# A change to a kernel

A Trainium2 kernel in raw Bass. Each change is traced through the code before it is run; then its result is given, and at the end why.

## The inputs

From the reference program:

~~~python
kernel_name = 'mk_perceiver_d2_seqx_r8_e2c65c'
~~~

The reference program's inputs, by name, type and shape:

~~~text
x: float32 [4, 128, 128]
ctx_1024: float32 [4, 2048, 128]
L0_xattn_Wq: float32 [128, 128]
L0_xattn_bq: float32 [128]
L0_xattn_Wk: float32 [128, 128]
L0_xattn_bk: float32 [128]
L0_xattn_Wv: float32 [128, 128]
L0_xattn_bv: float32 [128]
L0_xattn_Wo: float32 [128, 128]
L0_xattn_bo: float32 [128]
L0_attn_W_in: float32 [128, 512]
L0_attn_conv_w: float32 [256, 1, 4]
L0_attn_conv_b: float32 [256]
L0_attn_W_x: float32 [256, 40]
L0_attn_W_dt: float32 [8, 256]
L0_attn_b_dt: float32 [256]
L0_attn_A_log: float32 [256, 16]
L0_attn_D: float32 [256]
L0_attn_W_out: float32 [256, 128]
L0_ffn_w_gate: float32 [512, 128]
L0_ffn_w_up: float32 [512, 128]
L0_ffn_w_down: float32 [128, 512]
L1_xattn_Wg: float32 [128, 128]
L1_xattn_bg: float32 [128]
L1_xattn_Wo: float32 [128, 128]
L1_xattn_bo: float32 [128]
L1_attn_w_qkv: float32 [384, 128]
L1_attn_w_proj: float32 [128, 128]
L1_attn_b_proj: float32 [128]
L1_attn_rel_bias_table: float32 [32, 16]
L1_ffn_W1: float32 [512, 128]
L1_ffn_b1: float32 [512]
L1_ffn_W2: float32 [128, 512]
L1_ffn_b2: float32 [128]
~~~

## The kernel

This version passes the check below. Parts that the changes do not touch are left out, as marked.

~~~python
from contextlib import ExitStack
import concourse.bass as bass
from concourse import mybir
ALU = mybir.AluOpType
ACT = mybir.ActivationFunctionType
F32 = mybir.dt.float32
BF16 = mybir.dt.bfloat16
AX = mybir.AxisListType.X
P = 128
NB = 4
D = 128
T = NB * P
NH, HD = 16, 8
HG = 4
NG = NH // HG
KEYS = 2048
NC = KEYS // P
DH = 2
NS = 16
DTR = 8
CONV = 4
INNER = 512
IC = INNER // P
NDA = 4
NBUCKET = 32
EPS = 1e-5
REGION = 15104
HIGHEST = 3.4e38
ROUND = 12582912.0
# ... lines 30 to 38 stand in the diff
        ("wqkvT", 3 * D), ("w_projT", D), ("bias_table", NH), ("bias_hot", 2 * P)]
ROWS = ["bo0", "bo1", "b_proj", "b2"]
LAG = 2
VALUES, SCALE, PROJECT, ADD, RSTD, NORM = 6, 7, 7, 8, 8, 9
# ... lines 43 to 46 left out
    b = (t - stage) // NG
    return b if (t - stage) % NG == 0 and 0 <= b < NB else None
def by_hand(t, stage):
    b = due(t, stage)
# ... lines 51 to 56 stand in the diff
EARLIER = NB - 1
CONV_BANKS = [(4, 7), (0, 5)]
GATE_BANKS = (2, 3)
LAST_GATE_BANK = 1
def places(fields):
    at, out = 0, {}
# ... lines 63 to 66 left out
def two_layers(nc, early, cols, late, rows, ctx_T, taps, ctx, out):
    st = ExitStack()
    with st:
        def sb(name, shape, dt=F32):
            return st.enter_context(nc.sbuf_tensor(name, shape, dt))
        def sem(name):
            return st.enter_context(nc.semaphore(name))
        ea, n_early = places(EARLY)
        co, n_cols = places(COLS)
        la, n_late = places(LATE)
        early_sb = sb("early_sb", [P, n_early])
        cols_sb = sb("cols_sb", [P, n_cols])
        late_sb = sb("late_sb", [P, n_late])
        rows_sb = sb("rows_sb", [P, len(ROWS), D])
        def E(name):
            return early_sb[:, ea[name][0]:ea[name][1]]
        def C(name, i=0, n=1):
            return cols_sb[:, co[name][0] + i:co[name][0] + i + n]
        def L(name):
            return late_sb[:, la[name][0]:la[name][1]]
        def row(name):
            return rows_sb[:, ROWS.index(name), :]
        ident = E("ident")
        ctx_T_sb = sb("ctx_T_sb", [P, NB, NC, P])
        ctx_sb = sb("ctx_sb", [P, NB, NC, D])
        bias_vec = sb("bias_vec", [NH, 2 * P])
        REL = 2 * P - 1
        bias_dram = nc.dram_tensor("bias_scratch", (NH, P * (REL + 2)), F32)
        X = [E("x").rearrange("p (b d) -> p b d", b=NB)]
        X += [sb(f"x{i}", [P, NB, D])[:, :, :] for i in range(1, 7)]
        xb = sb("xb", [P, NB, D])
# ... lines 98 to 101 left out
        xn = sb("xn", [P, NB, D])
        xn_T = sb("xn_T", [P, T])
        ones = sb("ones", [P, P])
# ... lines 105 to 111 stand in the diff
        k_T = sb("k_T", [P, T])
        v_heads = sb("v_heads", [P, NB, HG, NG, HG, HD])
        neg_max = sb("neg_max", [P, 4, HG])
# ... lines 115 to 121 left out
        def turn(branch, shape, dt=F32, at=None):
            size = 1
            for n in shape:
                size *= n
            words = size if dt == F32 else size // 2
            at = used.get(branch, 0) if at is None else at
            used[branch] = at + words
            assert used[branch] <= REGION, (branch, used[branch])
            flat = region[:, at:at + words]
            if dt != F32:
                flat = flat.bitcast(dt)
            if len(shape) == 1:
                return flat
            names = "abcdef"[:len(shape)]
            return flat.rearrange(f"p ({' '.join(names)}) -> p {' '.join(names)}", **dict(zip(names, shape)))
        decay = turn("ssm", [NDA, T])
# ... lines 138 to 144 stand in the diff
        loop_at = used["ssm"]
        w_tap = turn("ssm", [CONV, DH * P])
# ... lines 147 to 155 stand in the diff
        y2 = turn("ssm", [DH, T])
        du_T = turn("ssm", [NB, DH, P])
        du_B = turn("ssm", [2, NB, DH, P])
# ... lines 159 to 165 stand in the diff
        w_tmp = sb("w_tmp", [P, INNER])
        w_abs = w_tmp
# ... lines 168 to 174 stand in the diff
        q_step = sb("q_step", [P, NB])
        q_inv = sb("q_inv", [P, NB])
        q_mul = sb("q_mul", [P, NB])
# ... lines 178 to 185 stand in the diff
        h_step = sb("h_step", [P, NB])
        h_inv = sb("h_inv", [P, NB])
        h_mul = sb("h_mul", [P, NB])
        h_out = sb("h_out", [P, NB])
        h_rnd = turn("swiglu_rest", [NB, INNER])
        hq = turn("swiglu_rest", [NB, INNER], BF16)
        hq_T = turn("swiglu_rest", [NB, IC, P], BF16)
        neg_biased = turn("self", [3, HG, P])
# ... lines 194 to 199 left out
        sums = sb("sums", [P, NB])
        inv = sb("inv", [P, NB])
        p2 = turn("gated", [2, 4, 512])
        p2_T = turn("gated", [4, 4, P])
        mix_T = turn("gated", [2, P])
        g_T = turn("gated", [T])
        rel_bias = turn("gated", [NH, P])
# ... lines 207 to 212 left out
        t1 = turn("mlp", [T])
        t2 = turn("mlp", [T])
        h_T = turn("mlp", [IC, T])
        h_r1 = turn("mlp", [IC, T])
        h_r2 = turn("mlp", [IC, T])
# ... lines 218 to 224 stand in the diff
            if n < 5:
                return c_region[:, n - 2, :]
            if n < 8:
                return (xn_T[:, :], k_T[:, :], xb[:, :, :].rearrange("p b d -> p (b d)"))[n - 5]
            if n < 12:
                return diff[:, n - 8].rearrange("p h k -> p (h k)")
            return X[n - 9].rearrange("p b d -> p (b d)")
        def c_full(n):
            n0, n1 = C_GROUPS[c_group(n)]
            return 16 * (n1 - n0)
        def c_group(n):
            return next(i for i, (n0, n1) in enumerate(C_GROUPS) if n0 <= n < n1)
        def drives_before(k):
            return k - DH * sum(n < k // DH for n in BY_PE)
# ... lines 239 to 249 left out
        def down_at(b):
            return (bank[0][:, 0:D], bank[7][:, 0:D], bank[7][:, 3 * P:4 * P], bank[6][:, 3 * P:4 * P])[b]
# ... lines 252 to 262 left out
        def v_slot(j):
            return (j + HG // 2) % HG
        names = """taps_in early_in cols_in cols_rest_in k_bias v_bias_ps v_bias late_in rows_in bias_out bias_in stored consts ones_set eps_set act_step dve_step
# ... lines 266 to 272 stand in the diff
        S = {n: sem("s_" + n) for n in names}
# ... lines 274 to 279 stand in the diff
        block = st.enter_context(nc.Block())
# ... lines 281 to 305 stand in the diff
            sp_.dma_start(skewed, bias_vec[:, None, 0:REL].to_broadcast([NH, P, REL])).then_inc(S["bias_out"], 16)
            sp_.wait_ge(S["bias_out"], 16)
            sp_.wait_ge(S["x_ready"], 3 * NB)
            by_query = bass.AP(bias_dram, P - 1, [[REL + 1, P], [P * (REL + 2), NH], [1, P]])
            sp_.dma_start(rel_bias[:, :, :], by_query).then_inc(S["bias_in"], 16)
            for b in (0, 2):
                sp_.wait_ge(S["x_ready"], 5 * NB + b + 1)
                sp_.dma_start(out[b], X[6][:, b, :]).then_inc(S["stored"], 16)
            sp_.wait_ge(S["stored"], 16 * NB)
        @block.gpsimd
        def _(pool):
            steps = [0]
            def link(ins):
                done(ins, "pool_step")
                steps[0] += 1
                pool.wait_ge(S["pool_step"], steps[0])
            done(pool.memset(ones[:, :], 1.0), "ones_set")
            link(pool.memset(wz[:, :, :, :, :].rearrange("p j g k d -> p (j g k d)"), 0.0))
            done(pool.memset(v_heads[:, :, :, :, :, :].rearrange("p b j g k d -> p (b j g k d)"), 0.0), "pads")
            link(pool.memset(ones_heads[:, :, :, :].rearrange("p j k d -> p (j k d)"), 0.0))
            own = bass.AP(ones_heads, 0, [[HG * HG * HD, P], [(HG + 1) * HD, HG], [1, HD]])
            done(pool.memset(own, 1.0), "ones_heads")
            done(pool.memset(xn_pad[:, :, 0:CONV - 1], 0.0), "pads")
            done(pool.memset(decay[:, :, 0:T:P], 0.0), "pads")
# ... lines 330 to 334 left out
            def add_bias(i, name):
# ... lines 336 to 340 left out
                done(pool.tensor_tensor(xb[:, :, :], X[i], row(name)[:, None, :].to_broadcast([P, NB, D]), ALU.add),
                     "xb_ready")
            pool.wait_ge(S["cols_in"], 16)
            masks = C("head_mask", 0, HG).rearrange("p (r k) -> p r k", r=2)
            link(pool.tensor_tensor(own_half[:, :], masks[:, :, 0], masks[:, :, 1], ALU.add))
            done(pool.tensor_scalar(k_bias[:, :], own_half[:, :], 0.0, C("bk"), ALU.is_gt, ALU.mult), "k_bias")
# ... lines 347 to 349 left out
            for j in range(CONV):
                done(pool.tensor_tensor(w_tap[:, j, :], L("w_in")[:, 0:DH * P], w_tap[:, j, :], ALU.mult), "w_tap")
            pool.wait_ge(S["w_scaled"], 1)
            def quantise_weight(i):
                top_q = 1.0 if i < 3 else 127.0
                if i:
                    pool.wait_ge(S["w_quant"], i)
                link(pool.tensor_scalar(w_tmp[:, :], L(w_names[i]), w_inv[:, i:i + 1], ROUND, ALU.mult, ALU.add))
                link(pool.tensor_scalar(w_tmp[:, :], w_tmp[:, :], ROUND + top_q, ROUND - top_q, ALU.min, ALU.max))
                done(pool.tensor_scalar(wq[i][:, :], w_tmp[:, :], -ROUND, 1.0, ALU.add, ALU.mult), "w_quant")
            for i in range(3):
                quantise_weight(i)
            pool.wait_ge(S["k_sb"], 2 * NB)
            pool.wait_ge(S["probs_T_sb"], 4 * NB)
# ... lines 364 to 377 stand in the diff
                    pool.wait_ge(S["y"], k - 2)
                done(pool.tensor_tensor(read[:, k % 3, :], state[:, k % 3, :], c_rows(n), ALU.mult), "read")
            for b in (2, 3):
                pool.wait_ge(S["xn"], 2 * NB + 2)
                pool.wait_ge(S["ln_rstd"], 2 * NB + b + 1)
                done(pool.tensor_scalar(xn[:, b, :], X[2][:, b, :], mv[:, b, 0:1], rstd[:, b:b + 1],
                                        ALU.subtract, ALU.mult), "xn")
            for b in (2, 3):
                pool.wait_ge(S["q_mul"], 2)
                link(pool.tensor_scalar(q_rnd[:, b, :], xn[:, b, :], q_mul[:, b:b + 1], ROUND, ALU.mult, ALU.add))
                done(pool.tensor_scalar(xq[:, b, :], q_rnd[:, b, :], -ROUND, None, ALU.add), "xq")
            for b in (2, 3):
                pool.wait_ge(S["h_mul"], 2)
                link(pool.tensor_scalar(h_rnd[:, b, :], hid[:, b, :], h_mul[:, b:b + 1], ROUND, ALU.mult, ALU.add))
                done(pool.tensor_scalar(hq[:, b, :], h_rnd[:, b, :], -ROUND, None, ALU.add), "hq")
# ... lines 393 to 397 left out
            for t in range(1, 4 * NB):
# ... lines 399 to 401 left out
                done(pool.tensor_tensor(diff[:, w % 4], neg_biased[:, t % 3],
                                        neg_max[:, w % 4, :, None].to_broadcast([P, HG, P]), ALU.subtract), "diff")
            add_bias(5, "b2")
        @block.scalar
        def _(act):
            steps = [0]
            def link(ins):
                done(ins, "act_step")
                steps[0] += 1
                act.wait_ge(S["act_step"], steps[0])
            def rsqrt_var(i, b):
                act.wait_ge(S["ln_mv"], NB * i + b + 1)
                link(act.activation(lnv[:, b:b + 1], mv[:, b, 1:2], ACT.Ln, bias=eps_col[:, :]))
                done(act.activation(rstd[:, b:b + 1], lnv[:, b:b + 1], ACT.Exp, scale=-0.5), "ln_rstd")
            def copy_xn_T(n, b):
                act.wait_ge(S["xnT"], NB * n + b + 1)
                dst = xn_pad[:, b, CONV - 1:] if n == 1 else xn_T[:, b * P:b * P + P]
                if n == 1:
                    act.wait_ge(S["pads"], 2)
                done(act.activation(dst, turned_xn(n, b), ACT.Copy), "xnT_sb")
            def keys_values(v):
                for r in range(2):
                    act.wait_ge(S["kv_ps"], 2 * v + 2 if v else r + 1)
                    done(act.activation(kv_T(v, r), kv_bank(v, r)[:, r * P:r * P + P], ACT.Identity,
                                        bias=k_bias[:, r:r + 1]), "k_sb")
            def channel_inputs(last, hf):
                cols = slice(EARLIER * P, T) if last else slice(0, EARLIER * P)
                src = bank[CONV_BANKS[1][hf]][:, 0:P] if last else bank[CONV_BANKS[0][hf]][:, 0:EARLIER * P]
                act.wait_ge(S["conv_ps"], DH * (NB if last else EARLIER) - DH + hf + 1)
                done(act.activation(u[:, hf, cols], src, ACT.Silu, bias=C("conv_b", hf)), "u")
# ... lines 432 to 438 left out
            def exponentials(w):
# ... lines 440 to 442 left out
                done(act.activation(probs_T[:, w % (2 * NG)].rearrange("p h q -> p (h q)"), step_bank(w)[:, :], ACT.Exp,
                                    scale=1.0 if w < 16 else -1.0), "probs_T_sb")
# ... lines 445 to 454 left out
            def magnitudes(i):
# ... lines 456 to 458 left out
                done(act.activation(w_abs[:, :], L(w_names[i]), ACT.Abs, accum_out=w_red[:, i:i + 1]), "w_abs")
# ... lines 460 to 491 left out
            def second_attention():
                for t in range(4 * NB):
# ... lines 494 to 499 left out
                    if t in (1, 3, LAST_QK):
                        self_keys((1, 3, LAST_QK).index(t) + 1)
# ... lines 502 to 512 left out
            act.wait_ge(S["cols_in"], 16)
            act.wait_ge(S["k_bias"], 1)
            keys_values(0)
            copy_xn_T(0, 2)
# ... lines 517 to 523 stand in the diff
            link(act.activation(a_rates, C("a_log", 0, DH * NS), ACT.Exp))
            done(act.activation(a_rates, a_rates, ACT.Copy, scale=-1.0), "a_neg")
            first_attention()
            for hf in range(DH):
                channel_inputs(False, hf)
                gates(hf)
            channel_inputs(True, 0)
# ... lines 531 to 547 stand in the diff
                     "duT_sb")
            def scale_du(n):
                i = BY_PE.index(n)
                if i >= 2:
                    act.wait_ge(S["drive_pe"], DH * (i - 1))
                elif i == 0:
                    act.wait_ge(S["b_tok"], 1)
                    act.wait_ge(S["duT_sb"], DH)
                for b in range(NB):
                    ins = act.activation(du_B[:, i % 2, b].rearrange("p h c -> p (h c)"), du_T[:, b].rearrange("p h c -> p (h c)"),
                                         ACT.Copy, scale=b_tok[:, b, n:n + 1])
# ... lines 559 to 565 stand in the diff
                    act.wait_ge(S["state"], k - NDA + 1)
                dst = decay[:, k % NDA, :].rearrange("p (b t) -> p b t", b=NB)[:, :, 1:]
# ... lines 568 to 573 stand in the diff
                if k in (2, 4):
                    copy_du_T(k // 2 - 1)
                if hf == DH - 1 and n + 2 in BY_PE:
                    scale_du(n + 2)
# ... lines 578 to 580 left out
            def copy_xq_T(b):
                act.wait_ge(S["xqT"], b + 1)
                done(act.activation(xq_T[:, b * P:b * P + P], turned_xq(b), ACT.Copy), "xqT_sb")
            def silu(b):
                act.wait_ge(S["q_gate"], b // 2 + 1)
                act.wait_ge(S["gate_ps"], b + 1)
                done(act.activation(sw[:, b, :], bank[1 + b % 2][:, :], ACT.Silu, scale=q_gate[:, b:b + 1]), "silu")
            def copy_hq_T(b):
                act.wait_ge(S["hqT"], b + 1)
                done(act.activation(hq_T[:, b].rearrange("p c t -> p (c t)"),
                                    turned_hq(b), ACT.Copy), "hqT_sb")
# ... lines 592 to 602 left out
            def copy_g(b):
                act.wait_ge(S["g_ps"], b + 1)
                done(act.activation(g_T[:, b * P:b * P + P], queries_at(b), ACT.Copy), "g_sb")
# ... lines 606 to 612 left out
            def copy_mix(b):
# ... lines 614 to 616 left out
                done(act.activation(mix_T[:, b % 2, :], bank[6][:, (b % 2) * P:(b % 2) * P + P], ACT.Copy), "mix_sb")
            for b in range(NB):
                act.wait_ge(S["shift"], b + 1)
                for g in range(4):
# ... lines 621 to 624 left out
                    done(act.activation(p2[:, b % 2, g, :], bank[g][:, :], ACT.Exp, bias=shift[:, b:b + 1],
# ... lines 626 to 630 left out
                if b == 0:
                    rsqrt_var(3, 3)
                    for late in (2, 3):
                        copy_xn_T(2, late)
                        copy_g(late)
# ... lines 636 to 653 left out
            for c in range(IC):
                act.wait_ge(S["hid_ps"], c + 1)
                done(act.activation(h_T[:, c, :], bank[c][:, :], ACT.Gelu, scale=zs[:, 0, 5:6],
                                    bias=C("b1", c)), "hid_sb")
# ... lines 658 to 667 left out
        def _(dve):
            steps = [0]
            def link(ins):
                done(ins, "dve_step")
                steps[0] += 1
                dve.wait_ge(S["dve_step"], steps[0])
# ... lines 674 to 693 left out
            def keys_values(v):
# ... lines 695 to 697 left out
                for r in range(2):
                    turned = v_tok_at(v, r).rearrange("p (g k d) -> p k g d", g=NG, k=HG)
                    slot = v_slot(half * r)
                    bias = v_bias[:, :].rearrange("p (g k d) -> p k g d", g=NG, k=HG)[:, half * r:half * r + half]
# ... lines 702 to 719 left out
            def queries(ph, b):
                dve.wait_ge(S["q_ps"], (2 if b else 1) if ph == 0 else 3 + b // (NB - 1))
                dve.wait_ge(S["cols_in"], 16)
                cols = slice(b * P, b * P + P)
# ... lines 724 to 726 left out
                    ins = dve.scalar_tensor_tensor(q_heads[:, :, cols], q, C("bq"), mask, ALU.add, ALU.mult)
# ... lines 728 to 764 left out
            def copy_last_turned():
                dve.wait_ge(S["xnT"], 2 * NB)
                dve.wait_ge(S["pads"], 2)
                done(dve.tensor_copy(xn_pad[:, NB - 1, CONV - 1:], turned_xn(1, NB - 1)), "xnT_sb")
            def first_attention():
# ... lines 770 to 773 left out
                dve.wait_ge(S["pads"], 1)
# ... lines 775 to 827 left out
            def second_attention():
                for t in range(4 * NB):
                    biased(16 + t)
                    if t == 0:
                        dve.wait_ge(S["neg_max"], 17)
                        done(dve.tensor_tensor(diff[:, 0], neg_biased[:, 0],
                                               neg_max[:, 0, :, None].to_broadcast([P, HG, P]), ALU.subtract), "diff")
                    if t in (1, 3, LAST_QK + 1):
                        queries(1, (1, 3, LAST_QK + 1).index(t) + 1)
# ... lines 837 to 848 left out
            def range_of_all(i):
# ... lines 850 to 852 left out
                link(dve.tensor_reduce(rng[:, i, :], bank[7][:, 256:256 + 2 * IC].rearrange("p (m c) -> p m c", m=2),
                                       AX, ALU.max))
            def affine_step(i):
                z = zs[:, i, :]
                link(dve.tensor_scalar(z[:, 0:1], rng[:, i, 0:1], rng[:, i, 1:2], 1e-8, ALU.add, ALU.max))
                done(dve.reciprocal(z[:, 1:2], z[:, 0:1]), "z_inv")
                dve.wait_ge(S["z_inv"], i + 1)
            def affine_bounds(i, w):
                z = zs[:, i, :]
                at = mark(dve.tensor_scalar(z[:, 7:8], rng[:, i, 1:2], z[:, 1:2], 255.0, ALU.mult, ALU.mult))
                done(dve.tensor_tensor(z[:, 5:6], z[:, 0:1], w_scale[:, w:w + 1], ALU.mult), "z_out")
                after(at)
                link(dve.tensor_scalar(z[:, 2:3], z[:, 7:8], ROUND, ROUND, ALU.add, ALU.max))
                link(dve.tensor_scalar(z[:, 6:7], z[:, 2:3], ROUND + 255.0, -1.0, ALU.min, ALU.mult))
                mark(dve.tensor_scalar(z[:, 3:4], z[:, 6:7], 2.0 * ROUND, None, ALU.add))
                link(dve.tensor_scalar(z[:, 4:5], z[:, 6:7], 2.0 * ROUND, 255.0, ALU.add, ALU.add))
            done(dve.memset(eps_col[:, :], EPS), "eps_set")
            link(dve.memset(round_col[:, :], ROUND))
            link(dve.memset(neg_round[:, :], -ROUND))
# ... lines 872 to 880 left out
            normed(0, 3)
            first_attention()
            reduce_weight(3)
# ... lines 884 to 924 stand in the diff
                done(dve.tensor_tensor_scan(state[:, k % 3, :], decay[:, k % NDA, :], bank[3 + k % 3][:, :], 0.0,
                                            ALU.mult, ALU.add), "state")
            last = NS * DH - 1
            dve.wait_ge(S["state"], last + 1)
            dve.wait_ge(c_in[c_group(NS - 1)], c_full(NS - 1))
            dve.wait_ge(S["y"], last - 2)
            done(dve.tensor_tensor(read[:, last % 3, :], state[:, last % 3, :], c_rows(NS - 1), ALU.mult),
                 "read_last")
            dve.wait_ge(S["gate_sb"], DH + 1)
            for hf in range(DH):
                dve.wait_ge(S["y"], DH * (NS - 1) + hf + 1)
                done(dve.tensor_tensor(y2[:, hf, :], bank[6 + hf][:, :], gate[:, hf, :], ALU.mult), "y2")
# ... lines 937 to 942 left out
            for b in range(NB):
                dve.wait_ge(S["out_ps"], b + 1)
                done(dve.tensor_tensor(X[2][:, b, :], bank[b][:, 0:P], X[1][:, b, :], ALU.add), "x_ready")
# ... lines 946 to 951 left out
            def token_steps(src, size, step, inv, mul, pair, ready, between=()):
                cols = slice(2 * pair, 2 * pair + 2)
                between = list(between) + [None] * 3
                at = mark(dve.tensor_reduce(size[:, cols], src[:, cols, :], AX, ALU.max, apply_absolute_value=True))
# ... lines 956 to 958 left out
                at = mark(dve.tensor_scalar(step[:, cols], size[:, cols], 1e-5, None, ALU.max))
# ... lines 960 to 962 left out
                at = mark(dve.reciprocal(inv[:, cols], step[:, cols]))
# ... lines 964 to 966 left out
                done(dve.tensor_scalar(mul[:, cols], inv[:, cols], 127.0, None, ALU.mult), ready)
            def rounded(src, mul, rnd, dst, b, ready):
                link(dve.tensor_scalar(rnd[:, b, :], src[:, b, :], mul[:, b:b + 1], ROUND, ALU.mult, ALU.add))
                done(dve.tensor_scalar(dst[:, b, :], rnd[:, b, :], -ROUND, None, ALU.add), ready)
# ... lines 971 to 973 left out
            for b in (0, 1):
                rounded(xn, q_mul, q_rnd, xq, b, "xq")
            def gate_up_scales(pair):
                cols = slice(2 * pair, 2 * pair + 2)
                dve.wait_ge(S["w_scaled"], 1)
                done(dve.tensor_scalar(q_gate[:, cols], q_step[:, cols], w_scale[:, 0:1], INV127, ALU.mult, ALU.mult),
                     "q_gate")
                return mark(dve.tensor_scalar(q_up[:, cols], q_step[:, cols], w_scale[:, 1:2], INV127,
                                              ALU.mult, ALU.mult))
# ... lines 983 to 991 left out
            def out_scale(pair):
                cols = slice(2 * pair, 2 * pair + 2)
# ... lines 994 to 1032 left out
            def gate_columns(pair):
                cols = slice(2 * pair, 2 * pair + 2)
# ... lines 1035 to 1134 left out
        def _(pe):
            def mm(dst, lhsT, rhs, start=True, stop=True):
                return pe.matmul(dst, lhsT, rhs, start=start, stop=stop)
# ... lines 1138 to 1154 left out
            def keep_warm(n, at):
                for _ in range(n):
                    mm(bank[at][:, 0:2 * P], ones[:, :].bitcast(BF16)[:, 0:P], ones[:, :].bitcast(BF16))
# ... lines 1158 to 1211 left out
            def small_rows(b0, b1):
                cols = slice(b0 * P, b1 * P)
# ... lines 1214 to 1218 left out
            def self_queries_keys(b0, b1):
                cols = slice(b0 * P, b1 * P)
# ... lines 1221 to 1256 left out
            def scores(ph, t, strips=2):
                b, g0 = t // NG, t % NG
                cols = slice(b * P, b * P + P)
# ... lines 1260 to 1279 left out
            def project(ph, b):
# ... lines 1281 to 1284 left out
                if v == 0:
                    pe.wait_ge(S["cols_rest_in"], 16)
# ... lines 1287 to 1346 left out
            def second_attention():
                for t in range(4 * NB):
                    if t in (NG, NG + 2):
                        scores(1, t)
                    elif t == 0:
                        scores(1, 0, NG)
                    if t == LAG:
                        keep_warm(FILLS["diffs"], 1)
# ... lines 1355 to 1369 left out
            keep_warm(FILLS["early_in"], 7)
# ... lines 1371 to 1373 left out
            done(mm(bank[5][:, 0:P], E("wqT"), xn_T[:, 0:P]), "q_ps")
            turn_xn(0, 0, 1)
            keep_warm(FILLS["ctx_in"], 2)
            keys_values(0)
            keep_warm(FILLS["queries"], 2)
            first_attention()
            pe.wait_ge(S["xnT_sb"], 2 * NB)
            pair_of_maxima()
            small_rows(0, EARLIER)
# ... lines 1383 to 1406 stand in the diff
                    pe.wait_ge(S["duT_sb"], hf)
                    pe.wait_ge(S["du_rest"], 1)
                else:
                    pe.wait_ge(S["du"], 1)
                    pe.wait_ge(S["b_tok"], 1)
                for b in range(NB):
                    ins = pe.transpose(bank[1][:, b * P:b * P + P], du[:, hf, b * P:b * P + P], ident)
                done(ins, "duT")
            def drive(k):
                n, hf = k // DH, k % DH
                pe.wait_ge(S["du_B"], BY_PE.index(n) + 1)
                pe.wait_ge(S["state"], k - 2)
                for b in range(NB):
                    ins = pe.transpose(bank[3 + k % 3][:, b * P:b * P + P], du_B[:, BY_PE.index(n) % 2, b, hf, :], ident)
                done(ins, "drive_pe")
            spread_b(0)
            spread_b(1)
            tokens_of_b()
            pe.wait_ge(S["skip"], DH)
            for hf in range(DH):
                mm(bank[6 + hf][:, :], skip[:, hf, :], u[:, hf, :], True, False)
            pe.wait_ge(S["b_tok"], 1)
# ... lines 1429 to 1439 stand in the diff
                    pe.wait_ge(S["read_last"], 1)
                else:
                    pe.wait_ge(S["read"], k + 1)
                done(mm(bank[6 + hf][:, :], ident, read[:, k % 3, :], False, n == NS - 1), "y")
            for hf in range(DH):
                pe.wait_ge(S["y2"], hf + 1)
                for b in range(NB):
                    ins = mm(bank[b][:, 0:P], y2[:, hf, b * P:b * P + P],
                             L("w_out")[:, hf * D:hf * D + D], hf == 0, hf == DH - 1)
                    if hf == DH - 1:
                        done(ins, "out_ps")
            def turn_xq(b):
                pe.wait_ge(S["xq"], b + 1)
                if b >= 2:
                    pe.wait_ge(S["xqT_sb"], b - 1)
                done(pe.transpose(turned_xq(b), xq[:, b, :], ident_b[:, :]), "xqT")
            def gate_up(b):
                pe.wait_ge(S["w_quant"], 2)
# ... lines 1458 to 1460 left out
                done(mm(bank[1 + b % 2][:, :], xq_T[:, b * P:b * P + P], wq[0][:, :]), "gate_ps")
                if b >= 2:
                    pe.wait_ge(S["hid"], b - 1)
                done(mm(bank[3 + b % 2][:, :], xq_T[:, b * P:b * P + P], wq[1][:, :]), "up_ps")
# ... lines 1465 to 1471 left out
            def down(b):
                pe.wait_ge(S["w_quant"], 3)
# ... lines 1474 to 1476 left out
                for c in range(IC):
                    ins = mm(down_at(b), hq_T[:, b, c, :], wq[2][:, c * P:c * P + P],
                             c == 0, c == IC - 1)
                done(ins, "down")
            keep_warm(FILLS["swiglu_in"], 5)
# ... lines 1482 to 1485 left out
            keep_warm(FILLS["gates"], 5)
# ... lines 1487 to 1490 left out
            keep_warm(FILLS["gates_rest"], 5)
# ... lines 1492 to 1495 left out
            keep_warm(FILLS["gated_in"], 1)
# ... lines 1497 to 1545 left out
            for b in range(NB):
                for g in range(4):
# ... lines 1548 to 1551 left out
                    for c in range(4):
                        ins = pe.transpose(bank[4 + w % 2][:, c * P:c * P + P], p2[:, b % 2, g, c * P:c * P + P], ident)
# ... lines 1554 to 1581 left out
            def late_project(b):
# ... lines 1583 to 1585 left out
                mm(late_proj(b), ident, xb[:, b, :], True, False)
                pe.wait_ge(S["attn"], v + 1)
                done(mm(late_proj(b), attn_T[:, v % 2, :], L("w_projT"), False, True), "proj")
            def turn_last_xn(b):
                pe.wait_ge(S["xn"], 5 * NB + b + 1)
                ins = pe.transpose(bank[6][:, b * P:b * P + P], xn[:, b, :], ident)
                if b == NB - 1:
                    done(ins, "xnT_all")
            def extremes(i):
                pe.wait_ge(S["ext"], NB + i)
                done(pe.transpose(bank[7][0:2 * IC, 384:512], ext[:, i, :, :].rearrange("p m c -> p (m c)"), ident),
                     "ext_ps")
                pe.wait_ge(S["ext_row"], i + 1)
                done(mm(bank[7][:, 256:256 + 2 * IC], ext_row[:, i:i + 1].to_broadcast([2 * IC, P]), ident_255[:, :]),
                     "ext_ps")
            turn_diff(8 * NB - 2)
            turn_diff(8 * NB - 1)
            late_project(2)
            heads(1, 3)
# ... lines 1605 to 1611 stand in the diff
            pe.wait_ge(S["x_ready"], 5 * NB)
            pe.wait_ge(S["w_quant"], 5)
            for c in range(IC):
                done(mm(bank[c][:, :], wq[3][:, c * P:c * P + P], xq_T[:, :]), "hid_ps")
            keep_warm(FILLS["hidden"], 4)
            extremes(1)
            keep_warm(FILLS["rounded"], 4)
            for i, c in enumerate((0, 1, IC - 1, 2)):
# ... lines 1620 to 1623 left out
                for b in range(NB):
                    ins = mm(bank[3 + b][:, 0:D], h_q[:, c, b * P:b * P + P], wq[4][:, c * P:c * P + P],
# ... lines 1626 to 1628 left out
def buckets():
    import math
    import numpy as np
    half, exact, far = NBUCKET // 2, NBUCKET // 4, 128
    rel = np.arange(2 * P) - (P - 1)
    dist = np.abs(rel)
    large = exact + (np.log(np.maximum(dist, 1).astype(np.float32) / np.float32(exact)) / np.float32(math.log(far / exact))
                     * np.float32(half - exact)).astype(np.int32)
    b = (rel > 0) * half + np.where(dist < exact, dist, np.minimum(large, half - 1))
    hot = np.zeros((P, 2 * P), np.float32)
    hot[b, np.arange(2 * P)] = 1.0
    return hot
def packed(inputs):
    import numpy as np
    a = {k: np.asarray(v) for k, v in inputs.items()}
    def rows_of(m, at=0):
        out = np.zeros((P, m.shape[1]), np.float32)
        out[at:at + m.shape[0]] = m
        return out
    def by_chunk(m):
        return m.reshape(-1, P, m.shape[1]).transpose(1, 0, 2).reshape(P, -1)
    def col(v):
        return v.reshape(-1, P).T
    head_mask = np.zeros((P, HG), np.float32)
# ... lines 1653 to 1673 stand in the diff
            "w_projT": a["L1_attn_w_proj"].T, "bias_table": rows_of(a["L1_attn_rel_bias_table"]), "bias_hot": buckets()}
    rows = [a[n] for n in ("L0_xattn_bo", "L1_xattn_bo", "L1_attn_b_proj", "L1_ffn_b2")]
    context = a["ctx_1024"]
    return {
        "early": np.ascontiguousarray(np.concatenate([early[n] for n, _ in EARLY], 1)),
        "cols": np.ascontiguousarray(np.concatenate([cols[n] for n, _ in COLS], 1)),
        "late": np.ascontiguousarray(np.concatenate([late[n] for n, _ in LATE], 1)),
        "rows": np.ascontiguousarray(np.concatenate(rows)),
        "ctx_T": np.ascontiguousarray(context.reshape(NB, P, NG, HG, D).transpose(0, 4, 3, 2, 1).reshape(NB, D, NC, P)),
        "taps": np.ascontiguousarray(a["L0_attn_conv_w"].reshape(DH * P, CONV).T.reshape(-1)),
        "ctx": np.ascontiguousarray(context),
    }
def kernel(**inputs):
# ... lines 1687 to 1690 left out
    args = [nc.dram_tensor(n, a.shape, mybir.dt.from_np(a.dtype), kind="ExternalInput").ap() for n, a in arrays.items()]
    out = nc.dram_tensor("out", (NB, P, D), F32, kind="ExternalOutput").ap()
# ... lines 1693 to 1695 left out
~~~

## The check

Each version is built for the chip and then run in the instruction-level simulator with its race detector on. The run must end, and the outputs must be finite and agree with the reference within bounds. A version can fail by a data race, a semaphore race, a deadlock, NaN or inf, wrong values, a read of memory that it has not written, or a refusal by the build. The simulator fills memory that was never written with NaN and refuses most reads of bytes that still belong to an earlier tile.

## Change 1, to the kernel above

~~~diff
--- before.py
+++ after.py
@@ -30,9 +30,9 @@
 INV255 = 1.0 / 255.0
 INV127 = 1.0 / 127.0
 BC = 2 * NS
-DBC = 3 * BC + DTR
+DBC = BC + DTR
 EARLY = [("x", T), ("ident", P), ("wqT", D), ("wkT", D), ("wvT", D)]
-COLS = [("bq", 1), ("bk", 1), ("bv", 1), ("head_mask", HG), ("conv_b", DH), ("b_dt", DH), ("d_skip", DH),
+COLS = [("bq", 1), ("bk", 1), ("bv", 1), ("head_mask", HG), ("conv_b", DH), ("d_skip", DH),
         ("a_log", DH * NS), ("b1", IC), ("bg", 1), ("one_hot", BC), ("woT", D)]
 LATE = [("w_in", 4 * P), ("w_x", DH * DBC), ("w_dt", DH * P), ("w_out", DH * D), ("w_gateT", INNER),
         ("w_upT", INNER), ("w_downT", INNER), ("w1T", INNER), ("w2T", INNER), ("wgT", D), ("wo1", D),
@@ -51,6 +51,9 @@
     return b if b is not None and b < BY_HAND else None
 BY_PE = (4, 5, 7, 8, 9, 11, 12, 13, 15)
 BY_B = tuple(n for n in range(NS) if n not in BY_PE)
+BY_SPREAD = BY_B[:4]
+BY_ROWS = BY_B[4:]
+ROWS_AFTER = {5: 6, 8: 10, 11: 14}
 C_GROUPS = [(0, 1), (1, 2), (2, 5), (5, 8), (8, 12), (12, NS)]
 LAST_TURN, LAST_QK = 2, 4
 FILLS = {"early_in": 24, "ctx_in": 3, "queries": 5, "dt_in": 6, "diffs": 9, "bounds": 12, "hidden": 18, "rounded": 13, "bc_parts": 16, "loop": 12, "swiglu_in": 32, "gates": 7, "gates_rest": 4, "gated_in": 13}
@@ -105,7 +108,6 @@
         eps_col = sb("eps_col", [P, 1])
         round_col = sb("round_col", [P, 1])
         ident_b = sb("ident_b", [P, P], BF16)
-        one_hot_b = sb("one_hot_b", [P, BC], BF16)
         own_half = sb("own_half", [P, 2])
         k_bias = sb("k_bias", [P, 2])
         v_bias = sb("v_bias", [P, P])
@@ -138,7 +140,6 @@
         wz = turn("heads", [HG, NG, HG, HD], at=used["ssm"])
         u = turn("ssm", [DH, T])
         gate = turn("ssm", [DH, T])
-        bc_parts = sb("bc_parts", [3 * BC, T], BF16)
         delta = turn("ssm", [DH, T])
         du = turn("ssm", [DH, T])
         a_neg = sb("a_neg", [P, DH, NS])
@@ -147,9 +148,7 @@
         xn_pad = turn("ssm", [NB, CONV - 1 + P])
         used["ssm"] = loop_at + 4 * T
         sp = turn("ssm", [DH, 3, T])
-        bc_rest = turn("ssm", [T])
-        dt_low = turn("ssm", [T])
-        bc_f32 = dt_low[0:BC, :]
+        small = turn("ssm", [T])
         state = turn("ssm", [3, T], at=loop_at)
         read = turn("ssm", [3, T])
         skip = turn("skip", [DH, P], at=loop_at + 12 * T)
@@ -159,7 +158,7 @@
         c_region = turn("ssm", [3, T])
         b_tok = sb("b_tok", [P, NB, NS])
         c_own = sb("c_own", [P, 2, T])
-        c_dram = nc.dram_tensor("c_scratch", (NS, T), F32)
+        c_dram = nc.dram_tensor("c_scratch", (BC, T), F32)
         w_red = sb("w_red", [P, 5])
         w_scale = sb("w_scale", [P, 5])
         w_inv = sb("w_inv", [P, 5])
@@ -168,7 +167,8 @@
         q_heads = turn("heads", [HG, T], at=8960)
         probs_T = turn("heads", [2 * NG, HG, P])
         w_names = ["w_gateT", "w_upT", "w_downT", "w1T", "w2T"]
-        wq = [sb(f"wq_{n}", [P, INNER], BF16) for n in w_names]
+        wq_rest = sb("wq_rest", [P, 2 * INNER], BF16)
+        wq = [sb(f"wq_{n}", [P, INNER], BF16) for n in w_names[:3]] + [wq_rest[:, 0:INNER], wq_rest[:, INNER:2 * INNER]]
         w_pair = sb("w_pair", [2, 1])
         w_diag = sb("w_diag", [2, 2])
         q_abs = sb("q_abs", [P, NB])
@@ -178,8 +178,9 @@
         q_gate = sb("q_gate", [P, NB])
         q_up = sb("q_up", [P, NB])
         q_rnd = turn("swiglu", [NB, D])
-        xq = sb("xq", [P, NB, D], BF16)
-        xq_T = sb("xq_T", [P, T], BF16)
+        xq_both = sb("xq_both", [P, 2 * T], BF16)
+        xq = xq_both[:, 0:T].rearrange("p (b d) -> p b d", b=NB)
+        xq_T = xq_both[:, T:2 * T]
         sw = turn("swiglu", [NB, INNER])
         hid = turn("swiglu_rest", [NB, INNER], at=8960)
         h_abs = sb("h_abs", [P, NB])
@@ -218,7 +219,11 @@
         h_q = turn("mlp", [IC, T], BF16)
         bank = [st.enter_context(nc.psum_tensor(f"bank{i}", [P, 512], F32)) for i in range(8)]
         def spread_bank(n):
-            return BY_B.index(n) % 2 * 2
+            return n % 2 * 2
+        def b_rows(n):
+            return {6: w_tmp[:, :], 10: wq_rest[:, :].bitcast(F32), 14: xq_both[:, :].bitcast(F32)}[n]
+        def unit(k):
+            return ((0, 0), (1, 0), (0, 1), (1, 1))[k] if k < 4 else (k // DH, k % DH)
         def c_rows(n):
             if n < 2:
                 return c_own[:, n, :]
@@ -266,7 +271,7 @@
             pool_step w_red w_abs w_pair w_diag w_all w_scaled w_quant bias_vec bias_sb ln_mv ln_rstd xn xnT xnT_sb x_ready
             xb_ready q_ps q_heads wz kv_ps k_sb v_tok_ps v_ps v_sb scores neg_max diff turned ones_heads
             probs_T_sb pv ln_sum inv_sum attn proj gates_ps conv_ps w_tap u gate_sb dbc_ps
-            bc_hi bc_parts dt_sb dt_ps sp_abs sp_exp dt_base delta delta_rest du du_rest read_last skip a_neg pads b_ps bc_f32 c_out
+            dt_ps sp_exp sp_log delta delta_rest du du_rest read_last skip a_neg pads b_ps small c_out
             decay drive drive_pe b_tok_ps b_tok duT duT_sb du_B state read y y2 out_ps q_mul q_rnd h_mul h_rnd xq q_gate xqT xqT_sb gate_ps up_ps silu
             hid hq hqT hqT_sb down g_ps g_sb g_scores c_gate_ps c_gate row_max shift p2 p2T p2T_sb mix mix_sb
             fin ext ext_ps ext_row rng z_inv z_out xnT_all xq8 hid_ps hid_sb h_round h_clip h_q h_q_last down8""".split()
@@ -274,6 +279,7 @@
         ctx_T_in = [sem(f"s_ctx_T_in{b}") for b in range(NB)]
         ctx_T_rest_in = sem("s_ctx_T_rest_in")
         ctx_in = [sem(f"s_ctx_in{b}") for b in range(NB)]
+        b_in = [sem(f"s_b_in{n}") for n in BY_ROWS]
         c_in = [sem(f"s_c_in{i}") for i in range(len(C_GROUPS))]
         def done(ins, name):
             return ins.then_inc(S[name], 1)
@@ -281,25 +287,30 @@
         @block.sync
         def _(sp_):
             sp_.dma_start(early_sb[:, :], early).then_inc(S["early_in"], 16)
-            small = co["woT"][0]
+            first_cols = co["woT"][0]
             sp_.dma_start(ctx_T_sb[:, 0, 0:NC // 2, :], ctx_T[0][:, 0:NC // 2, :]).then_inc(ctx_T_in[0], 16)
-            sp_.dma_start(cols_sb[:, 0:small], cols[:, 0:small]).then_inc(S["cols_in"], 16)
+            sp_.dma_start(cols_sb[:, 0:first_cols], cols[:, 0:first_cols]).then_inc(S["cols_in"], 16)
             sp_.dma_start(ctx_T_sb[:, 0, NC // 2:NC, :], ctx_T[0][:, NC // 2:NC, :]).then_inc(ctx_T_rest_in, 16)
             for b in range(1, NB):
                 sp_.dma_start(ctx_T_sb[:, b, :, :], ctx_T[b]).then_inc(ctx_T_in[b], 16)
                 if b == 1:
-                    sp_.dma_start(cols_sb[:, small:], cols[:, small:]).then_inc(S["cols_rest_in"], 16)
+                    sp_.dma_start(cols_sb[:, first_cols:], cols[:, first_cols:]).then_inc(S["cols_rest_in"], 16)
             sp_.dma_start(rows_sb[:, :, :].rearrange("p r d -> p (r d)"),
                           rows.partition_broadcast(P)).then_inc(S["rows_in"], 16)
             sp_.dma_start(late_sb[:, :], late).then_inc(S["late_in"], 16)
             sp_.dma_start(w_tap[:, :, :].rearrange("p j c -> p (j c)"), taps.partition_broadcast(P)).then_inc(S["taps_in"], 16)
             for b in range(NB):
                 sp_.dma_start(ctx_sb[:, b, :, :], ctx[b].rearrange("(p r) d -> p r d", r=NC)).then_inc(ctx_in[b], 16)
-            sp_.wait_ge(S["bc_f32"], 1)
-            sp_.dma_start(c_dram.ap(), bc_f32[NS:BC, :]).then_inc(S["c_out"], 16)
+            sp_.wait_ge(S["small"], 1)
+            sp_.dma_start(c_dram.ap(), small[0:BC, :]).then_inc(S["c_out"], 16)
             sp_.wait_ge(S["c_out"], 16)
             for n in range(NS):
-                sp_.dma_start(c_rows(n), bass.AP(c_dram, n * T, [[0, P], [1, T]])).then_inc(c_in[c_group(n)], 16)
+                sp_.dma_start(c_rows(n), bass.AP(c_dram, (NS + n) * T, [[0, P], [1, T]])).then_inc(c_in[c_group(n)], 16)
+                if n in ROWS_AFTER:
+                    m = ROWS_AFTER[n]
+                    if m == 6:
+                        sp_.wait_ge(S["w_quant"], 3)
+                    sp_.dma_start(b_rows(m), bass.AP(c_dram, m * T, [[0, P], [1, T]])).then_inc(b_in[BY_ROWS.index(m)], 16)
             sp_.wait_ge(S["bias_sb"], 1)
             sp_.wait_ge(S["state"], 2)
             skewed = bass.AP(bias_dram, 0, [[P * (REL + 2), NH], [REL + 2, P], [1, REL]])
@@ -364,14 +375,11 @@
             pool.wait_ge(S["pv"], NB)
             for hf in range(DH):
                 done(pool.tensor_scalar(skip[:, hf, :], ident, C("d_skip", hf), None, ALU.mult), "skip")
-            pool.wait_ge(S["dt_base"], DH)
-            pool.wait_ge(S["sp_exp"], DH)
-            done(pool.tensor_tensor(delta[:, 1, :], du[:, 1, :], sp[:, 1, 1, :], ALU.add), "delta_rest")
             pool.wait_ge(S["delta_rest"], 1)
             pool.wait_ge(S["u"], 2 * DH)
             done(pool.tensor_tensor(du[:, 1, :], delta[:, 1, :], u[:, 1, :], ALU.mult), "du_rest")
             for k in range(NS * DH - 1):
-                n = k // DH
+                n = unit(k)[0]
                 pool.wait_ge(S["state"], k + 1)
                 pool.wait_ge(c_in[c_group(n)], c_full(n))
                 if k >= 3:
@@ -517,7 +525,6 @@
             copy_xn_T(0, 3)
             act.wait_ge(S["v_bias_ps"], 1)
             done(act.activation(v_bias[:, :], kv_bank(0, 1)[:, 0:P], ACT.Copy), "v_bias")
-            done(act.activation(one_hot_b[:, :], C("one_hot", 0, BC), ACT.Copy), "consts")
             done(act.activation(ident_b[:, :], ident, ACT.Copy), "consts")
             done(act.activation(ident_255[:, :], ident[0:2 * IC, 0:2 * IC], ACT.Copy, scale=INV255), "consts")
             a_rates = a_neg[:, :, :].rearrange("p a n -> p (a n)")
@@ -531,17 +538,16 @@
             last_gates()
             channel_inputs(True, 1)
             act.preload_act_table_set("natural_log_exp_and_others")
-            act.wait_ge(S["dbc_ps"], 1)
-            done(act.activation(dt_low[96:96 + DTR, :], bank[6][96:96 + DTR, :], ACT.Copy), "dt_sb")
-            act.wait_ge(S["bc_f32"], 1)
-            done(act.activation(bc_parts[:, :], bank[6][0:3 * BC, :], ACT.Copy), "bc_hi")
-            for hf in range(DH):
+            def decayed(hf):
                 act.wait_ge(S["dt_ps"], hf + 1)
-                done(act.activation(sp[:, hf, 0, :], bank[4 + hf][:, :], ACT.Abs, bias=C("b_dt", hf)), "sp_abs")
-            for hf in range(DH):
-                act.wait_ge(S["sp_abs"], hf + 1)
-                link(act.activation(sp[:, hf, 2, :], sp[:, hf, 0, :], ACT.Exp, scale=-1.0))
-                done(act.activation(sp[:, hf, 1, :], sp[:, hf, 2, :], ACT.Ln, bias=1.0), "sp_exp")
+                link(act.activation(sp[:, hf, 0, :], bank[4 + hf][:, :], ACT.Abs))
+                done(act.activation(sp[:, hf, 2, :], sp[:, hf, 0, :], ACT.Exp, scale=-1.0), "sp_exp")
+            def logarithm(hf):
+                act.wait_ge(S["sp_exp"], hf + 1)
+                done(act.activation(sp[:, hf, 1, :], sp[:, hf, 2, :], ACT.Ln, bias=1.0), "sp_log")
+            decayed(0)
+            logarithm(0)
+            decayed(1)
             def copy_du_T(hf):
                 act.wait_ge(S["duT"], hf + 1)
                 done(act.activation(du_T[:, :, hf, :], bank[1][:, :].rearrange("p (b c) -> p b c", b=NB), ACT.Copy),
@@ -559,7 +565,7 @@
                 done(ins, "du_B")
             act.wait_ge(S["a_neg"], 1)
             for k in range(NS * DH):
-                n, hf = k // DH, k % DH
+                n, hf = unit(k)
                 if n == 0:
                     act.wait_ge(S["delta_rest" if hf else "delta"], 1)
                 if k >= NDA:
@@ -568,6 +574,7 @@
                 src = delta[:, hf, :].rearrange("p (b t) -> p b t", b=NB)[:, :, 1:]
                 done(act.activation(dst, src, ACT.Exp, scale=a_neg[:, hf, n:n + 1]), "decay")
                 if k == 0:
+                    logarithm(1)
                     act.wait_ge(S["b_tok_ps"], 1)
                     done(act.activation(b_tok[:, :, :], bank[1][:, 0:P].rearrange("p (b n) -> p b n", b=NB)[:, :, 0:NS],
                                         ACT.Copy), "b_tok")
@@ -884,41 +891,45 @@
             reduce_weight(4)
             weight_maxima()
             dve.wait_ge(S["dbc_ps"], 1)
-            done(dve.tensor_copy(bc_f32[:, :], bank[6][0:BC, :]), "bc_f32")
+            done(dve.tensor_copy(small[0:DBC, :], bank[6][0:DBC, :]), "small")
             weight_inverses()
-            dve.wait_ge(S["bc_hi"], 1)
-            for rest, end in ((bank[6], 2 * BC), (bc_rest, BC)):
-                link(dve.tensor_tensor(bc_rest[0:end, :], rest[0:end, :], bc_parts[0:end, :], ALU.subtract))
-                done(dve.tensor_copy(bc_parts[0:end, :], bc_rest[0:end, :]), "bc_parts")
-                dve.wait_ge(S["bc_parts"], 1 if end > BC else 2)
-            for hf in range(DH):
-                dve.wait_ge(S["sp_abs"], hf + 1)
-                done(dve.tensor_scalar(du[:, hf, :], bank[4 + hf][:, :], C("b_dt", hf), 0.0, ALU.add, ALU.max), "dt_base")
-            dve.wait_ge(S["dt_base"], 1)
-            dve.wait_ge(S["sp_exp"], 1)
-            done(dve.tensor_tensor(delta[:, 0, :], du[:, 0, :], sp[:, 0, 1, :], ALU.add), "delta")
+            def steps_of(hf):
+                dve.wait_ge(S["dt_ps"], hf + 1)
+                dve.wait_ge(S["sp_log"], hf + 1)
+                done(dve.scalar_tensor_tensor(delta[:, hf, :], bank[4 + hf][:, :], 0.0, sp[:, hf, 1, :], ALU.max, ALU.add),
+                     "delta_rest" if hf else "delta")
+            steps_of(0)
             dve.wait_ge(S["delta"], 1)
             dve.wait_ge(S["u"], DH + 1)
             done(dve.tensor_tensor(du[:, 0, :], delta[:, 0, :], u[:, 0, :], ALU.mult), "du")
             def drive(k):
-                n, hf = k // DH, k % DH
-                dve.wait_ge(S["b_ps"], BY_B.index(n) + 1)
+                n, hf = unit(k)
+                if n in BY_SPREAD:
+                    dve.wait_ge(S["b_ps"], n + 1)
+                    b_of = bank[spread_bank(n)][:, :]
+                else:
+                    dve.wait_ge(b_in[BY_ROWS.index(n)], 16)
+                    b_of = b_rows(n)
                 if k >= 3:
                     dve.wait_ge(S["state"], k - 2)
-                done(dve.tensor_tensor(bank[3 + k % 3][:, :], du[:, hf, :], bank[spread_bank(n)][:, :], ALU.mult), "drive")
+                done(dve.tensor_tensor(bank[3 + k % 3][:, :], du[:, hf, :], b_of, ALU.mult), "drive")
             dve.wait_ge(S["du"], 1)
             drive(0)
             for k in range(NS * DH):
                 if k == 1:
+                    steps_of(1)
+                    drive(1)
+                elif k == 2:
+                    dve.wait_ge(S["du_rest"], 1)
                     drive(2)
-                    dve.wait_ge(S["du_rest"], 1)
-                    drive(1)
-                if k >= 2 and k + 1 < NS * DH and (k + 1) // DH not in BY_PE:
+                elif k == 3:
+                    drive(3)
+                if 3 <= k < NS * DH - 1 and (k + 1) // DH not in BY_PE:
                     drive(k + 1)
                 if k // DH in BY_PE:
                     dve.wait_ge(S["drive_pe"], DH * BY_PE.index(k // DH) + k % DH + 1)
                 else:
-                    dve.wait_ge(S["drive"], 3 if k == 1 else drives_before(k) + 1)
+                    dve.wait_ge(S["drive"], drives_before(k) + 1)
                 dve.wait_ge(S["decay"], k + 1)
                 if k >= 3:
                     dve.wait_ge(S["read"], k - 2)
@@ -1383,24 +1394,22 @@
             done(small_rows(EARLIER, NB), "dbc_ps")
             spread_maxima()
             keep_warm(FILLS["dt_in"], 1)
-            pe.wait_ge(S["dt_sb"], 1)
             for hf in range(DH):
-                done(mm(bank[4 + hf][:, :], L("w_dt")[96:96 + DTR, hf * P:hf * P + P], dt_low[96:96 + DTR, :]), "dt_ps")
-            keep_warm(FILLS["bc_parts"], 1)
-            pe.wait_ge(S["bc_parts"], 2)
-            pe.wait_ge(S["consts"], 2)
+                mm(bank[4 + hf][:, :], L("w_dt")[0:1, hf * P:hf * P + P], ones[0:1, 0:1].to_broadcast([1, T]), True, False)
+            pe.wait_ge(S["small"], 1)
+            for hf in range(DH):
+                done(mm(bank[4 + hf][:, :], L("w_dt")[BC:DBC, hf * P:hf * P + P], small[BC:DBC, :], False, True), "dt_ps")
+            pe.wait_ge(S["consts"], 1)
             def spread_b(n):
-                i = BY_B.index(n)
-                if i >= 2:
-                    pe.wait_ge(S["drive"], DH * (i - 1) + (i == 2))
+                if n >= 2:
+                    pe.wait_ge(S["drive"], n + 1)
                 else:
                     pe.wait_ge(S["gate_sb"], DH + 1)
-                done(mm(bank[spread_bank(n)][:, :], one_hot_b[0:3 * BC, n:n + 1].to_broadcast([3 * BC, P]),
-                        bc_parts[:, :]), "b_ps")
+                done(mm(bank[spread_bank(n)][:, :], C("one_hot", n)[0:BC].to_broadcast([BC, P]), small[0:BC, :]), "b_ps")
             def tokens_of_b():
-                pe.wait_ge(S["bc_f32"], 1)
+                pe.wait_ge(S["small"], 1)
                 for b in range(NB):
-                    ins = pe.transpose(bank[1][:, b * BC:b * BC + BC], bc_f32[:, b * P:b * P + P], ident[0:BC, 0:BC])
+                    ins = pe.transpose(bank[1][:, b * BC:b * BC + BC], small[0:BC, b * P:b * P + P], ident[0:BC, 0:BC])
                 done(ins, "b_tok_ps")
             def turn_du(hf):
                 if hf:
@@ -1429,11 +1438,11 @@
             keep_warm(FILLS["loop"], 1)
             turn_du(0)
             for k in range(NS * DH):
-                n, hf = k // DH, k % DH
-                if k == 1:
+                n, hf = unit(k)
+                if k in (1, 2):
+                    spread_b(k + 1)
+                if k == 2:
                     turn_du(1)
-                if hf == 0 and n + 2 in BY_B:
-                    spread_b(n + 2)
                 if (k + 3) // DH in BY_PE:
                     drive(k + 3)
                 if k == NS * DH - 1:
@@ -1605,7 +1614,7 @@
             late_project(3)
             for b in range(NB):
                 turn_last_xn(b)
-            pe.wait_ge(S["consts"], 3)
+            pe.wait_ge(S["consts"], 2)
             extremes(0)
             keep_warm(FILLS["bounds"], 4)
             pe.wait_ge(S["xq8"], 1)
@@ -1653,21 +1662,21 @@
     one_hot = np.zeros((P, BC), np.float32)
     for p in range(P):
         head_mask[p, p // HD % HG] = HD ** -0.5
-        if p < 3 * BC:
-            one_hot[p, p % BC] = 1.0
+        if p < BC:
+            one_hot[p, p] = 1.0
     head_rows = np.zeros((P, D), np.float32)
     for h in range(NH):
         head_rows[h, h * HD:(h + 1) * HD] = 1.0
     w_x = a["L0_attn_W_x"]
-    w_x = np.concatenate([w_x[:, DTR:]] * 3 + [w_x[:, :DTR]], 1)
+    w_x = np.concatenate([w_x[:, DTR:], w_x[:, :DTR]], 1)
     early = {"x": a["x"].transpose(1, 0, 2).reshape(P, T), "ident": np.eye(P, dtype=np.float32),
              "wqT": a["L0_xattn_Wq"].T, "wkT": a["L0_xattn_Wk"].T, "wvT": a["L0_xattn_Wv"].T}
     cols = {"bq": col(a["L0_xattn_bq"]), "bk": col(a["L0_xattn_bk"]), "bv": col(a["L0_xattn_bv"]), "head_mask": head_mask,
             "conv_b": col(a["L0_attn_conv_b"]),
-            "b_dt": col(a["L0_attn_b_dt"]), "d_skip": col(a["L0_attn_D"]), "a_log": by_chunk(a["L0_attn_A_log"]),
+            "d_skip": col(a["L0_attn_D"]), "a_log": by_chunk(a["L0_attn_A_log"]),
             "b1": col(a["L1_ffn_b1"]), "bg": col(a["L1_xattn_bg"]), "one_hot": one_hot,
             "woT": a["L0_xattn_Wo"].T, "head_rows": head_rows}
-    late = {"w_in": a["L0_attn_W_in"], "w_x": by_chunk(w_x), "w_dt": rows_of(a["L0_attn_W_dt"], 96),
+    late = {"w_in": a["L0_attn_W_in"], "w_x": by_chunk(w_x), "w_dt": rows_of(a["L0_attn_W_dt"], BC) + rows_of(a["L0_attn_b_dt"][None, :]),
             "w_out": by_chunk(a["L0_attn_W_out"]), "w_gateT": a["L0_ffn_w_gate"].T, "w_upT": a["L0_ffn_w_up"].T,
             "w_downT": by_chunk(a["L0_ffn_w_down"].T), "w1T": a["L1_ffn_W1"].T, "w2T": by_chunk(a["L1_ffn_W2"].T),
             "wgT": a["L1_xattn_Wg"].T, "wo1": a["L1_xattn_Wo"], "wqkvT": a["L1_attn_w_qkv"].T,
~~~

### Trace

1. The hunks in order.
 - Constants: `DBC` goes from 104 to 40; `b_dt` leaves `COLS`; `BY_SPREAD`=(0,1,2,3), `BY_ROWS`=(6,10,14), `ROWS_AFTER`={5:6, 8:10, 11:14}.
 - Buffers: `one_hot_b`, `bc_parts`, `bc_rest` and `dt_low` go; `small` [T] arrives in the ssm region; `c_dram` becomes (32,T); `wq_rest` and `xq_both` merge old tensors.
 - Helpers `spread_bank`, `b_rows`, `unit`. Semaphores `small`, `sp_log`, `b_in`.
 - SP: all 32 rows go to `c_dram`, with B rows loaded back. Pool: the `delta_rest` add goes. Act: `decayed`, `logarithm`. DVE: `small` copy, `steps_of`, `drive` order. PE: bias matmuls in banks 4/5, fp32 spread, `spread_b` at k=1,2. `consts` counts drop by one. Host packing follows.

2. Packing. `w_x` is now [B, C, dt], so rows 0..15 are B, 16..31 C, 32..39 dt. `rows_of(W_dt, BC)` fills rows 32..39 and adds `b_dt` in row 0. PE uses `L("w_dt")[BC:DBC]` with `small[BC:DBC]`: both start at partition 32, eight rows. The bias matmul uses row 0 on both sides. C rows are read at `(NS + n) * T`, B rows at `m * T`. The values agree.

3. Softplus: `scalar_tensor_tensor(delta, bank, 0.0, sp[...,1,:], max, add)` gives max(x,0)+ln(1+exp(-|x|)), with the bias already in PSUM. It has one PSUM input, which is legal for VectorE. `decayed` links Abs before Exp; `logarithm(hf)` waits `sp_exp` hf+1. Correct.

4. Bias matmuls come before `pe.wait_ge(S["small"], 1)`. Do they overwrite banks 4 and 5 while Act still reads convolutions there? `CONV_BANKS` puts the last half-channel in bank 5. The preceding `small_rows(EARLIER, NB)` contracts over both halves of `u`, whose final part is written by the Act instruction that reads bank 5. Its waits are left out, but reading all of `u` requires them. The two groups are in different banks, so neither first matmul clears the other's bits. The Trainium skill warns of different row tiles in one bank at the same time: row tile 0 then row tile 32 in bank 4. The bank 5 bias matmul and the wait on `small` lie between them, and that page states that matmuls start and complete in program order. Only a small doubt remains.

5. The removed `bc_parts` wait also ordered PE after DVE's `weight_inverses()`, which reads a result of `spread_maxima` in an unseen bank. Is that read exposed? Before the `skip` matmuls into banks 6 and 7, PE waits `skip` 2; pool makes `skip` after `pool.wait_ge(S["w_scaled"], 1)`, and quantisation needs the scale. That covers banks 6 and 7 if the `w_scaled` increment that pool waits for follows DVE's read. Bank 1 is already overwritten by `keep_warm(..., 1)` straight after `spread_maxima`, and 4/5 were written before `bc_parts` in the old order too. Bank 3 is next written by DVE itself. Banks 0 and 2 would be exposed; the location line is left out, so a residue of doubt stays.

6. Region places, relative to `loop_at`, in units of T: state 0..3, read 3..6, sp 4..10, small 10..11, y2 6..8, du_T 8..10, du_B 10..14. `small` shares bytes with `du_B[0]`, written by Act in `scale_du(4)` at k=5. PE readers: `spread_b(3)` at PE k=2 stands before `turn_du(1)`; `scale_du(4)` follows `copy_du_T(1)`, which waits `duT` 2. PE completes in order, so all spreads, tokens and dt reads are over.

7. The DMA that reads `small[0:BC]` must also be over. `turn_du(1)` at PE k=2 follows y(0), which waits `read` 1; pool's read(0) waits `c_in[0]`; SP issues that load after waiting `c_out` 16. So the DMA is ordered before `duT` 2. Closed.

8. `sp` overlap: `copy_du_T(0)` at Act k=2 writes 8..10, over `sp[1,1]` and `sp[1,2]`. `unit(2)`=(0,1), so Act waits `delta_rest` first, after DVE consumed `sp[1,1]`. read(1) at 4..5 and read(2) at 5..6 touch `sp[0]`, consumed before `delta`. Closed.

9. First trips. `unit`: k=0 (0,0), 1 (1,0), 2 (0,1), 3 (1,1), 4 (2,0). DVE: drive(0), state(0). k=1: `steps_of(1)` needs `sp_log` 2, from Act's `logarithm(1)` after decay(0); then drive(1), state(1). k=2 waits `du_rest`, which pool makes from `delta_rest` before its read loop; drive(2). k=3: drive(3), drive(4), where drive(4) waits `b_ps` 3.
 PE: y(0) waits read 1; k=1 `spread_b(2)` waits `drive` 3; k=2 `spread_b(3)` waits `drive` 4, met by drive(3) before DVE's own wait for `b_ps` 4 at k=5. No cycle is found.

10. Spread banks: 0,2,0,2. Bank 0 is reused after drive(0) and drive(2), count 3; bank 2 after drive(1) and drive(3), count 4. Exactly n+1 each. drive(1) writes bank 4 after `sp_log` 2, so both Act reads of 4 and 5 are past; drive(2) writes bank 5 after DVE's wait for `du_rest`, which pool makes after `delta_rest`, raised by `steps_of(1)`.

11. `drives_before(k)+1`: k=1 gives 2, k=3 gives 4; k=12 (n=6) gives 12-4+1=9, and drives 0..7 come first, so drive(12) is the ninth. k=28 (n=14): of `BY_PE`, 4,5,7,8,9,11,12,13 are below, 28-16+1=13; drives are 8+2+2 before it. Correct.

12. Row buffers. `w_tmp` is loaded after `w_quant` 3, when pool has finished with it for weights 0..2; the Act magnitudes precede `w_scaled`. The shown `range(3)` leaves weights 3 and 4 for later pool code; the read loop waits on state up to 31 before pool moves on, and drives 12, 20, 28 are older. `wq_rest` and `xq_both` each hold 1024 bf16, that is 512 fp32 words. Every load has its own `b_in`, waited at 16. DVE writes `xq` after its own loop. SP's wait on `w_quant` depends on no later SP DMA, so it cannot close a cycle.

13. Last trip: k=31 is n=15, PE drives; read_last, y and y2 counts are unchanged. `consts` has two increments and the printed waits are 1 and 2. Operands: `C("one_hot", n)[0:BC]` broadcast is fp32 like `small`. SBUF shrinks overall.

14. The forecast is a pass. The riskiest new access is `small` under `du_B[0]`, closed by `act.wait_ge(S["duT"], hf + 1)`. Remaining doubts are the unseen bank of `spread_maxima` and the two row tiles in banks 4 and 5.

Verdict before the run: it passes the check (chance of passing: 80 in 100).

### Result

The version failed with a data race.

~~~text
PsumBankConflict: PSUM bank conflict (core 0): PE WRITE(bank4) and the earlier PE WRITE(bank4) both use PSUM bank 4, partitions 0-31, and nothing orders them: the earlier instruction is PE instruction #430 and engine PE is only synchronized with PE instructions through #422. PSUM collision: two Tensor Engine matmuls from different row tiles (stationary operands at SBUF partitions 0 and 32, tiling mode 32x128) write the same PSUM bank quadrant (partitions 0-127 and 0-127) without ordering. The PE array runs different row tiles of one tiling mode concurrently; on trn2 this is NRT error 1004 (PSUM_COLLISION) at 4 or more fp32 columns per matmul and silently wrong sums at 1-2 columns.
Prior Instruction I-2440 :  PE Matmult out=[dt.float32@bank4_set:[[512, 128], [1, 512]]] in=[dt.float32@ones_set:[[128, 1], [0, 512]], dt.float32@late_sb_set+592:[[4704, 1], [1, 128]]] start_tensor_calc=True stop_tensor_calc=False tile_size=(32, 128) tile_position=(0, 0) 
Current Instruction I-2443 :  PE Matmult wait:S[s_small]>=1 out=[dt.float32@bank4_set:[[512, 128], [1, 512]]] in=[dt.float32@region_set+494592:[[15104, 8], [1, 512]], dt.float32@late_sb_set+151120:[[4704, 8], [1, 128]]] start_tensor_calc=False stop_tensor_calc=True tile_size=(32, 128) tile_position=(32, 0)  update:S[s_dt_ps]++1
~~~

## Trying a fix

Step 4 found it: prior I-2440 is the bias matmul (partition 0), current I-2443 the `w_dt` matmul (partition 32), both in bank 4. Program order does not separate row tiles; `small` counts a DVE copy. PE must await both bias matmuls, covering bank 5's identical pair.

~~~diff
--- before.py
+++ after.py
@@ -272,5 +272,5 @@
             xb_ready q_ps q_heads wz kv_ps k_sb v_tok_ps v_ps v_sb scores neg_max diff turned ones_heads
             probs_T_sb pv ln_sum inv_sum attn proj gates_ps conv_ps w_tap u gate_sb dbc_ps
-            dt_ps sp_exp sp_log delta delta_rest du du_rest read_last skip a_neg pads b_ps small c_out
+            dt_bias dt_ps sp_exp sp_log delta delta_rest du du_rest read_last skip a_neg pads b_ps small c_out
             decay drive drive_pe b_tok_ps b_tok duT duT_sb du_B state read y y2 out_ps q_mul q_rnd h_mul h_rnd xq q_gate xqT xqT_sb gate_ps up_ps silu
             hid hq hqT hqT_sb down g_ps g_sb g_scores c_gate_ps c_gate row_max shift p2 p2T p2T_sb mix mix_sb
@@ -1396,5 +1396,6 @@
             keep_warm(FILLS["dt_in"], 1)
             for hf in range(DH):
-                mm(bank[4 + hf][:, :], L("w_dt")[0:1, hf * P:hf * P + P], ones[0:1, 0:1].to_broadcast([1, T]), True, False)
+                done(mm(bank[4 + hf][:, :], L("w_dt")[0:1, hf * P:hf * P + P], ones[0:1, 0:1].to_broadcast([1, T]), True, False), "dt_bias")
+            pe.wait_ge(S["dt_bias"], DH)
             pe.wait_ge(S["small"], 1)
             for hf in range(DH):
~~~

`dt_bias` reaches `DH` only when both bias matmuls have completed, so neither row-32 matmul can overlap its row-0 partner. The wait depends on nothing later and closes no cycle. Change 1 dropped six named semaphores and added five in all; one more restores the former total. Sums and flags stay the same. The main risk is a later fault hidden by this stop, such as the left-out bank of `spread_maxima`. Chance of passing: 84 in 100.

The patched version passed the check.

The run confirms that ordering both bias matmuls before the `small` group clears the reported conflict and that no later fault stops the check; the patched version was not run on a chip. The patch cures the fault: completion of the first writer is now awaited. It gives up a possible overlap, since bank 4's second matmul also waits for bank 5's bias matmul. Bank 5's own pair was not reported separately, and no run tested it alone.

## Why change 1 failed

The deciding rule stands in the message and in the PSUM page of the Trainium skill: different row tiles may not access one bank at the same time, and software must synchronize them. A wait on another engine's count supplies that order only if the count itself depends on the first matmul.

Before the change, each of these banks received a single dt matmul from partition 96, with the start and stop flags both set. The bias was added afterwards from `C("b_dt", hf)` by Act and DVE, so there was no pair to order.

On a chip the same page reports error 1004 for such overlapping writes at 4 or more columns; these have 512. Whether this pair overlaps on silicon, with the bank 5 matmul and the `small` wait between, is not run; nothing in the code forbids it.

The trace in hindsight. Step 4 went wrong. It found the exact pair, then dismissed it because "matmuls start and complete in program order". In-order completion does not mean that one matmul has completed before the next starts, and row tiles can run concurrently. The test to make was whether any wait counted a completion of the bias matmuls; they were bare `mm` calls without `done`.

Step 14 kept the pair only as a residual doubt; its forecast of a pass was wrong, and the riskiest new access was this pair, not `small` under `du_B[0]`. Step 5 has banks 6 and 7 covered by `skip` and `w_scaled` on a condition: that rests on `w_scaled` being raised after DVE's read of the bank, and the lines that raise it are not printed. The patched version keeps the removal of the `bc_parts` wait discussed there, and the check accepts it. Step 6 also leans on PE order, but there `duT` is a completion increment on a later matmul, which in-order completion does support.

To carry over. When two matmuls from different row tiles of one tiling mode write the same PSUM bank and quadrant, whether or not they belong to one accumulation group, look for an explicit PE drain between them, or a wait before the later one whose count depends, directly or through other engines, on the earlier one's completion; PE program order does not supply that order.
